# A change to a kernel

A Trainium2 kernel in raw Bass. Each change is traced through the code before it is run; then its result is given, and at the end why.

## The inputs

The reference program's inputs, by name, type and shape:

~~~text
x: float32 [1250, 1024]
src: int32 [20000]
dst: int32 [20000]
edge_weight: float32 [20000]
L0_gnn_wenc: float32 [500, 1024]
L0_gnn_benc: float32 [500]
L0_gnn_wdec: float32 [1024, 500]
L0_gnn_bdec: float32 [1024]
L0_gnn_conv_weight: float32 [500, 500]
L0_gnn_lin_weight: float32 [500, 500]
L0_ffn_rhs: float32 [1024, 1024]
L1_gnn_W1: float32 [1024, 512]
L1_gnn_b1: float32 [512]
L1_gnn_Wg: float32 [4, 1024, 1]
L1_gnn_bg: float32 [4, 1]
L1_ffn_W_r: float32 [1024, 1024]
L1_ffn_W_k: float32 [1024, 1024]
L1_ffn_W_v: float32 [1024, 1024]
L1_ffn_mu_r: float32 [1024]
L1_ffn_mu_k: float32 [1024]
~~~

## The kernel

This version passes the check below. Parts that the changes do not touch are left out, as marked.

~~~python
from contextlib import ExitStack
import concourse.bass as bass
from concourse import mybir
F32 = mybir.dt.float32
BF16 = mybir.dt.bfloat16
F32R = mybir.dt.float32r
I32 = mybir.dt.int32
I16 = mybir.dt.int16
ALU = mybir.AluOpType
ACT = mybir.ActivationFunctionType
AX = mybir.AxisListType
N, D, E = 1250, 1024, 20000
TN = 125
NT = N // TN
CH = E // TN
EMB = 500
MB = EMB // TN
KD = D // 128
H = 512
STEPS = 4
W = 22
NWIN = -(-N // W)
PADN = 1275
HALF = 512
MAGIC = float(3 << 22)
EPS = 1e-5
COLS = [(0, 418), (418, 416), (834, 416)]
RING = 5
PARTS = 3 * NT
SLOTS = 4
DENSE = 3 * MB * KD + NT * MB
X_PARTS = [(0, 1), (1, 2), (3, 7)]
GROUPS = [(0, 4), (4, 4), (8, 2)]
HALVES = 2
HT = NT // HALVES
HN = HT * TN
BLOCKS = 3 * KD
HP = HN + 1
HGROUPS = [(0, 314), (314, 312)]
REAL = [(0, 314), (314, 311)]
OPERAND = [0, 1, 1, 0]
MIX_AT = {5: (0, 1, 2), 6: (3, 4, 5), 7: (6, 7)}
STORES = [(0, 4), (4, 6), (6, 8)]
ARENA = 52360
SPLIT = 35744
def group_end(n):
    return KD * min(n + 1, 12) + MB * max(n + 1 - 12, 0)
def build(nc, x, src, dst, edge_w, wenc_t, benc, wdec_t, bdec, conv, lin_t, rhs, W1, b1, Wg, bg,
          W_ffn, mu_r, mu_k, out):
    with ExitStack() as ctx:
        def sem(name):
            return ctx.enter_context(nc.semaphore(name))
        def sb(name, shape, dt=F32):
            return ctx.enter_context(nc.sbuf_tensor(name, shape, dt))
        arena_low = sb("arena_low", [128, SPLIT])
        arena_high = sb("arena_high", [128, ARENA - SPLIT])
        arena_base = nc.sbuf_base - 4 * ARENA
        def own(name, off, shape, dt=F32R):
            return nc.alloc_sbuf_tensor_at(name, shape, dt, offset=arena_base + 4 * off)
        def aligned(off):
            return -(-off // 8) * 8
        def at(off, n, rows=TN):
            if off + n <= SPLIT:
                return arena_low[0:rows, off:off + n]
            return arena_high[0:rows, off - SPLIT:off - SPLIT + n]
        def tiles(off, a, b, rows=TN):
            return at(off, a * b, rows).rearrange("p (a b) -> p a b", b=b)
        edges = tiles(0, 2 * NT, PADN)
        counts = edges[:, NT:2 * NT, :]
        X = tiles(0, NT, D)
        o_tail = NT * D
        assert PADN >= N + W
        raw2 = [at(o_tail + b * D, D, 128) for b in range(2)]
        xT = tiles(o_tail, KD, TN, 128)
        o_a = aligned(2 * NT * PADN)
        xlnT = tiles(o_a, KD, N, 128)
        h2 = tiles(o_a, NT, EMB)
        qT = at(o_a, NT * KD * TN // 2, 128).bitcast(BF16).rearrange("p (t k n) -> p t k n", t=NT, k=KD)
        counts16 = at(NT * PADN, NT * N // 2).bitcast(I16).rearrange("p (s n) -> p s n", n=N)
        g_lo = own("g_lo", NT * PADN + NT * N // 2, [128, NT, H])
        g_hi = own("g_hi", o_a, [128, NT, H])
        o_b = aligned(o_a + NT * H)
        houtT = tiles(o_b, MB, N)
        state = own("state", o_b, [128, NT, H], F32)[0:TN]
        o_c = aligned(o_b + NT * H)
        assert o_c == SPLIT
        wenc = tiles(o_c, KD, EMB, 128)
        wdec = tiles(o_c, MB, D)
        w1 = tiles(o_c, KD, H, 128)
        m_scratch = own("m_scratch", o_c, [128, RING, 4 * TN], F32)
        o_hi = aligned(o_c + RING * 4 * TN)
        o_lo = aligned(o_hi + RING * 4 * TN)
        m_hi = own("m_hi", o_hi, [128, RING, 4 * TN])
        m_lo = own("m_lo", o_lo, [128, RING, 4 * TN])
        diag = tiles(o_lo + RING * 4 * TN, NT, TN)
        o_d = o_c + KD * H
        hT = tiles(o_d, MB, N)
        qR = at(o_d, KD * D // 2, 128).bitcast(BF16).rearrange("p (k n) -> p k n", k=KD)
        o_e = aligned(o_d + NT * H)
        xin = [at(o_e + b * D, D) for b in range(2)]
        y = [at(o_e + (2 + b) * D, D) for b in range(2)]
        convw = tiles(o_e, MB, EMB)
        linw = tiles(o_e + 2 * D, MB, EMB)
        raw1 = [at(o_e + b * D, D, 128) for b in range(2)]
        qtile = [at(o_e + b * D // 2, D // 2).bitcast(BF16) for b in range(2)]
        b1_row = at(o_e, H)
        tmp = [at(o_e + D + b * H, H) for b in range(2)]
        o_f = aligned(o_e + 4 * D)
        bdec_row = at(o_f, D)
        rs_row = at(o_f + D, D, 128)
# ... lines 111 to 114 left out
        def columns(i, k=1):
            return at(o_f + i * CH, k * CH)
# ... lines 117 to 126 left out
        win_hot = at(o_e + 2 * D + SLOTS * 252, SLOTS * NT * W // 2).bitcast(BF16).rearrange("p (b w) -> p b w", b=SLOTS)
        w_raw = [own(f"w_raw{b}", o_tail + b * D, [128, D], F32) for b in range(2)]
        o_xop = [aligned(o_tail + 2 * D), o_a]
        x_hi = [own(f"x_hi{b}", o_xop[b], [128, KD, HP]) for b in range(2)]
        x_lo = [own(f"x_lo{b}", aligned(o_xop[b] + KD * HP), [128, KD, HP]) for b in range(2)]
        o_mixed = aligned(o_xop[0] + 2 * KD * HP)
# ... lines 133 to 141 left out
        prod = [at(o_f + D + b * HN, HN, 128) for b in range(2)]
        assert o_mixed + 2 * HP <= o_w[0] and o_w[0] + D <= o_a
        assert o_xop[1] + 2 * KD * HP <= SPLIT and o_mixt + 2 * HN <= o_e + 2 * D
        assert aligned(o_e + 2 * D) + 2 * D <= o_f and o_w[1] + D <= ARENA
        ident = sb("ident", [128, 128])
        identb = sb("identb", [128, 128], BF16)
# ... lines 148 to 162 left out
        linv = sb("linv", [128, NT])
        magic = sb("magic", [128, 2])
        dot_a = sb("dot_a", [128, NT])
        dot_b = sb("dot_b", [128, NT])
        bias_b = sb("bias_b", [128, STEPS * NT])
        bg_row = sb("bg_row", [128, STEPS])
        mu = sb("mu", [128, 4, KD])
        ps = ctx.enter_context(nc.psum_tensor("ps", [128, 8, HALF], F32))
        def bank(i, n=HALF, rows=TN, o=0):
            return ps[0:rows, i, o:o + n]
        def tile_of(a, t):
            return a[:, bass.ds(t, 1), :].rearrange("p a d -> p (a d)")
        ld_edges, ld_enc, ld_conv, ld_lin, ld_dec = (sem("ld_edges"), sem("ld_enc"), sem("ld_conv"),
                                                       sem("ld_lin"), sem("ld_dec"))
        ld_x = [sem("ld_x0"), sem("ld_x1")]
        ld_X = [sem(f"ld_X{i}") for i in range(len(X_PARTS))]
        ld_raw1 = [sem("ld_raw1_0"), sem("ld_raw1_1")]
        ld_raw2 = [sem("ld_raw2_0"), sem("ld_raw2_1")]
        ld_w1, ld_b1, ld_small, ld_bdec = sem("ld_w1"), sem("ld_b1"), sem("ld_small"), sem("ld_bdec")
        ld_wg = [sem("ld_wg0"), sem("ld_wg1")]
        ld_block = [sem("ld_block0"), sem("ld_block1")]
        consts = sem("consts")
        matrices_zero, plain_ready, part01_ready, part2_ready, deg_rows = (
            sem("matrices_zero"), sem("plain_ready"), sem("part01_ready"), sem("part2_ready"), sem("deg_rows"))
        ln_var, ln_std, ln_step, ln_out = sem("ln_var"), sem("ln_std"), sem("ln_step"), sem("ln_out")
        turned, turned_out = sem("turned"), sem("turned_out")
        prep, prep_max, npass_set, window_set = sem("prep"), sem("prep_max"), sem("npass_set"), sem("window_set")
        hot_ready, chunk_sum, chunk_added, edges_done = (sem("hot_ready"), sem("chunk_sum"), sem("chunk_added"),
                                                         sem("edges_done"))
        deg_sum, deg_col, deg_root, dis_set = sem("deg_sum"), sem("deg_col"), sem("deg_root"), sem("dis_set")
        counts_set = sem("counts_set")
        mm, mm_out = sem("mm"), sem("mm_out")
        dec_mm, dec_out, xb_ready = sem("dec_mm"), sem("dec_out"), sem("xb_ready")
        rabs, rmax, rmax_all, rscale, rmul, rround, rq = (sem("rabs"), sem("rmax"), sem("rmax_all"), sem("rscale"), sem("rmul"),
                                                    sem("rround"), sem("rq"))
        q_step, q_rounded, q_turned, q_copied = sem("q_step"), sem("q_rounded"), sem("q_turned"), sem("q_copied")
        int_mm, int_scaled, x2_ready = sem("int_mm"), sem("int_scaled"), sem("x2_ready")
        g0_mm, g0_out, g0_added, dots = sem("g0_mm"), sem("g0_out"), sem("g0_added"), sem("dots")
        bias_set, diag_set, a_row, tanh_out = sem("bias_set"), sem("diag_set"), sem("a_row"), sem("tanh_out")
        m_set, hi_set, lo_set, g_hi_set, g_lo_set = (sem("m_set"), sem("hi_set"), sem("lo_set"), sem("g_hi_set"),
                                                     sem("g_lo_set"))
        slot_free, g_mm, g_out, x3_ready = sem("slot_free"), sem("g_mm"), sem("g_out"), sem("x3_ready")
        mu_set, part_mix, mix_set, x_hi_set, x_lo_set = (sem("mu_set"), sem("part_mix"), sem("mix_set"),
                                                         sem("x_hi_set"), sem("x_lo_set"))
        half_turned, half_copied, col_set = sem("half_turned"), sem("half_copied"), sem("col_set")
        zero_col = sem("zero_col")
        w_hi_set, w_lo_set, block_mm = sem("w_hi_set"), sem("w_lo_set"), sem("block_mm")
        relu_set = sem("relu_set")
        gate_set, act_set, act_hi_set, act_lo_set = (sem("gate_set"), sem("act_set"), sem("act_hi_set"),
                                                     sem("act_lo_set"))
        prod_set, turned_back, y_out = sem("prod_set"), sem("turned_back"), sem("y_out")
        stored = sem("stored")
        x_t = x.rearrange("(t p) d -> p t d", p=TN)
        out_t = out.rearrange("(t p) d -> p t d", p=TN)
        rhs_t = rhs.rearrange("(k p) n -> p k n", p=128)
        NG = 12 + NT + 12
        NM = STEPS * PARTS
        part_list = [(g, t0, cnt, s) for g, (t0, cnt) in enumerate(GROUPS) for s in range(NT)]
        block = ctx.enter_context(nc.Block())
        @block.sync
        def _(sp):
# ... lines 224 to 231 left out
            sp.dma_start(benc_c[0:TN, :], benc).then_inc(ld_enc, 16)
            sp.dma_start(bg_row[0:TN, :], bg.partition_broadcast(TN)).then_inc(ld_small, 16)
            sp.dma_start(mu[:, 0, :], mu_r).then_inc(ld_small, 16)
            sp.dma_start(mu[:, 1, :], mu_k).then_inc(ld_small, 16)
            sp.wait_ge(ln_out, NT)
            sp.dma_start(convw, conv.rearrange("(k p) m -> p k m", p=TN)).then_inc(ld_conv, 16)
            sp.wait_ge(edges_done, 1)
            sp.dma_start(linw, lin_t.rearrange("(k p) m -> p k m", p=TN)).then_inc(ld_lin, 16)
            sp.dma_start(bdec_row, bdec.partition_broadcast(TN)).then_inc(ld_bdec, 16)
            sp.wait_ge(mm, 12)
            sp.dma_start(wdec, wdec_t.rearrange("(k p) m -> p k m", p=TN)).then_inc(ld_dec, 16)
            sp.wait_ge(mm, 12 + NT)
            for k in range(KD):
                if k >= 2:
                    sp.wait_ge(rmax, k - 1)
                sp.dma_start(raw1[k % 2], rhs_t[:, k, :]).then_inc(ld_raw1[k % 2], 16)
            sp.wait_ge(mm, NG)
            for i, (t0, k) in enumerate(X_PARTS):
                sp.dma_start(X[:, t0:t0 + k, :], x_t[:, t0:t0 + k, :]).then_inc(ld_X[i], 16)
            for k in range(KD):
                if k >= 2:
                    sp.wait_ge(rq, k - 1)
                sp.dma_start(raw2[k % 2], rhs_t[:, k, :]).then_inc(ld_raw2[k % 2], 16)
            sp.wait_ge(dec_mm, 2 * NT)
            sp.dma_start(w1, W1.rearrange("(k p) m -> p k m", p=128)).then_inc(ld_w1, 16)
            sp.wait_ge(q_turned, NT)
            sp.dma_start(b1_row, b1.partition_broadcast(TN)).then_inc(ld_b1, 16)
            sp.wait_ge(xb_ready, NT)
            sp.dma_start(wg_row[0], Wg[0].partition_broadcast(TN)).then_inc(ld_wg[0], 16)
            sp.wait_ge(int_scaled, 2 * NT)
            sp.dma_start(wg_row[1], Wg[1].partition_broadcast(TN)).then_inc(ld_wg[1], 16)
            sp.wait_ge(g0_out, NT)
            for b in range(2):
                sp.dma_start(w_raw[b][:], W_ffn[b]).then_inc(ld_block[b], 16)
            for k in range(2, STEPS):
                sp.wait_ge(dots, 2 * NT * (k - 1))
                sp.dma_start(wg_row[k % 2], Wg[k].partition_broadcast(TN)).then_inc(ld_wg[k % 2], 16)
            def load_weights(half, first):
                with sp.Fori(first, BLOCKS - 1, 2) as i:
                    for b in range(2):
                        sp.wait_ge(w_lo_set, half * BLOCKS + i + b - 1)
                        sp.dma_start(w_raw[b][:], W_ffn[bass.ds(i + b, 1)].rearrange("a p m -> p (a m)")
                                     ).then_inc(ld_block[b], 16)
            def store(half, d0, d1):
                sp.wait_ge(y_out, 2 * (half * KD + d1))
                nodes, columns = slice(half * HT, (half + 1) * HT), slice(d0 * 128, d1 * 128)
                sp.dma_start(out_t[:, nodes, columns], X[:, nodes, columns]).then_inc(stored, 16)
            load_weights(0, 2)
# ... lines 280 to 285 left out
        def _(pool):
# ... lines 287 to 296 left out
            pool.iota(iota[:], [[1, NT * W]], base=0, channel_multiplier=0,
                      allow_small_or_imprecise_dtypes=True).then_inc(consts, 1)
            pool.iota(win_start[:], [[W, NWIN]], base=0, channel_multiplier=0,
                      allow_small_or_imprecise_dtypes=True).then_inc(consts, 1)
            pool.wait_ge(prep, 3)
            pool.partition_all_reduce(reduced, extremes, TN, bass.bass_isa.ReduceOp.max).then_inc(prep_max, 1)
# ... lines 303 to 313 left out
            pool.wait_ge(edges_done, 1)
            pool.tensor_tensor(deg_sum_rows, counts[:, 0, 0:N], counts[:, 1, 0:N], ALU.add).then_inc(deg_rows, 1)
            for s in range(2, NT):
                pool.wait_ge(deg_rows, s - 1)
                pool.tensor_tensor(deg_sum_rows, deg_sum_rows, counts[:, s, 0:N], ALU.add).then_inc(deg_rows, 1)
            pool.wait_ge(rmax, KD)
            pool.wait_ge(counts_set, 2)
            pool.partition_all_reduce(inv_row, rs_row, 128, bass.bass_isa.ReduceOp.absmax).then_inc(rmax_all, 1)
            pool.wait_ge(ld_bdec, 16)
            pool.wait_ge(rscale, 2)
            for t in range(NT):
                for i, (t0, _) in enumerate(X_PARTS):
                    if t == t0:
                        pool.wait_ge(ld_X[i], 16)
                pool.tensor_tensor(X[:, t, :], X[:, t, :], bdec_row, ALU.add).then_inc(xb_ready, 1)
                if t < KD:
                    pool.wait_ge(ld_raw2[t % 2], 16 * (t // 2 + 1))
                    pool.tensor_tensor(raw2[t % 2], raw2[t % 2], inv_row, ALU.mult).then_inc(rmul, 1)
            with pool.Fori(0, NT) as t:
                pool.wait_ge(g0_out, t + 1)
                xt = X[:, bass.ds(t, 1), 0:H].rearrange("p a d -> p (a d)")
                pool.tensor_tensor(xt, xt, tile_of(state, t), ALU.add).then_inc(g0_added, 1)
            def low_part(k, p):
                m = slice(0, part_list[p][2] * TN)
                pool.wait_ge(hi_set, k * PARTS + p + 1)
                pool.tensor_tensor(m_lo[0:TN, p % RING, m], m_scratch[0:TN, p % RING, m],
                                   m_hi[0:TN, p % RING, m].bitcast(F32), ALU.subtract).then_inc(lo_set, 1)
            def low_weights(i, b):
                pool.wait_ge(w_hi_set, i + 1)
                pool.tensor_tensor(w_lo[b][:], w_raw[b][:], w_hi[b][:].bitcast(F32), ALU.subtract).then_inc(w_lo_set, 1)
            def add_state(t):
                pool.wait_ge(g_out, (STEPS - 1) * NT + t + 1)
                pool.tensor_tensor(X[:, t, H:D], X[:, t, H:D], state[:, t, :], ALU.add).then_inc(x3_ready, 1)
            with pool.Fori(0, STEPS - 1) as k:
                for p in range(PARTS):
                    low_part(k, p)
            for b in range(2):
# ... lines 351 to 361 left out
        def _(dve):
            def stats(xt, n):
                dve.bn_stats(st[0:TN, 0:6], xt[:, 0:HALF]).then_inc(ln_step, 1)
                dve.bn_stats(st[0:TN, 6:12], xt[:, HALF:D]).then_inc(ln_step, 1)
                dve.wait_ge(ln_step, n * 3 + 2)
                dve.bn_aggr(mv[0:TN, :], st[0:TN, :]).then_inc(ln_var, 1)
                dve.wait_ge(ln_std, n + 1)
                dve.reciprocal(rstd[0:TN, :], std[0:TN, :]).then_inc(ln_step, 1)
                dve.wait_ge(ln_step, n * 3 + 3)
            def normalise(dst_ap, xt):
                dve.tensor_scalar(dst_ap, xt, mv[0:TN, 0:1], rstd[0:TN, :],
                                  ALU.subtract, ALU.mult).then_inc(ln_out, 1)
            dve.wait_ge(consts, 10)
            count = [0]
            def then(ins):
                count[0] += 1
                ins.then_inc(prep, 1)
                dve.wait_ge(prep, count[0])
# ... lines 380 to 414 left out
            def hots(c, b):
                dve.tensor_scalar(lo_hot[:, b, 3, 0:TN], iota[0:TN, 0:TN], src_lo[:, bass.ds(c, 1)], None,
                                  ALU.is_equal).then_inc(plain_ready, 1)
                dve.tensor_scalar(win_hot[:, b, :], iota[0:TN, :], key[:, bass.ds(c, 1)], None,
                                  ALU.is_equal).then_inc(hot_ready, 1)
            start_regs = [dve.alloc_register(f"start{b}") for b in range(SLOTS)]
            def windows_of(c, n):
                dve.reg_load(start_regs[0:n], base_i[0:1, bass.ds(c, n)])
                return [dve.snap(r, min_val=0, max_val=N - 1) for r in start_regs[0:n]]
            def add_chunk(start, b, i, first=False):
                dve.wait_ge(chunk_sum, i + 1)
                if not first:
                    dve.wait_ge(chunk_added, i)
                window = edges[:, :, bass.ds(start, W)]
                dve.tensor_tensor(window, bank(4 + b, 2 * NT * W).rearrange("p (a w) -> p a w", w=W),
                                  window, ALU.add).then_inc(chunk_added, 1)
# ... lines 431 to 434 left out
                def step(ins):
                    in_pass[0] += 1
                    ins.then_inc(window_set, 1)
                    dve.wait_ge(window_set, j * 9 + in_pass[0])
# ... lines 439 to 485 left out
            for t in range(NT):
# ... lines 487 to 498 left out
                dve.tensor_reduce(amax[0:TN, :], y[t % 2], AX.X, ALU.max,
                                  apply_absolute_value=True).then_inc(q_step, 1)
                dve.wait_ge(q_step, 3 * t + 1)
                dve.tensor_scalar(lscale[0:TN, t:t + 1], amax[0:TN, :], 1e-12, 1.0 / 127.0, ALU.max,
# ... lines 503 to 505 left out
            def dot_products(gt, k, t):
                for i, (dot, junk) in enumerate(((dot_a, tmp[0]), (dot_b, tmp[1]))):
                    dve.tensor_tensor_reduce(junk, gt, wg_row[k % 2][:, i * H:(i + 1) * H], 1.0, 0.0,
                                             ALU.mult, ALU.add, dot[0:TN, t:t + 1]).then_inc(dots, 1)
            def integer_tile(t):
                if t > 2:
                    dve.wait_ge(dots, 2 * t - 4)
                for h in range(2):
                    dve.wait_ge(int_mm, 2 * t + h + 1)
                    if t:
                        dve.wait_ge(x2_ready, 2 * t + h - 1)
                    dve.scalar_tensor_tensor(tmp[h], bank(h), lscale[0:TN, t:t + 1],
                                             rs_row[0:TN, h * HALF:(h + 1) * HALF], ALU.mult,
                                             ALU.mult).then_inc(int_scaled, 1)
                    dve.wait_ge(int_scaled, 2 * t + h + 1)
                    xh = X[:, t, h * HALF:(h + 1) * HALF]
                    dve.tensor_tensor(xh, xh, tmp[h], ALU.add).then_inc(x2_ready, 1)
                dve.wait_ge(x2_ready, 2 * t + 2)
                stats(X[:, t, :], t + 2 * NT)
                dve.wait_ge(turned, 2 * NT + 2 * t)
                normalise(y[1], X[:, t, :])
            def graph_input(t):
                dve.wait_ge(g0_mm, t + 1)
                dve.tensor_tensor(state[:, t, :], bank(4), b1_row, ALU.add).then_inc(g0_out, 1)
                dve.wait_ge(g0_out, t + 1)
                dve.wait_ge(x2_ready, 2 * min(t + 3, NT))
                dve.wait_ge(dots, 2 * t)
                dot_products(state[:, t, :], 0, t)
            dve.wait_ge(ld_wg[0], 16)
            dve.wait_ge(ld_b1, 16)
            dve.wait_ge(q_rounded, 2 * NT)
            integer_tile(0)
            integer_tile(1)
            for t in range(2, NT):
                integer_tile(t)
                graph_input(t - 2)
            graph_input(NT - 2)
            graph_input(NT - 1)
            def bias_and_diag(k, t0, cnt):
                dve.wait_ge(dots, 2 * (NT * k + t0 + cnt))
                dve.tensor_scalar(bias_b[0:TN, k * NT + t0:k * NT + t0 + cnt], dot_b[0:TN, t0:t0 + cnt], bg_row[0:TN, k:k + 1], None,
                                  ALU.add).then_inc(bias_set, 1)
                for t in range(t0, t0 + cnt):
                    dve.tensor_scalar(diag[:, t, :], ident[0:TN, 0:TN], dot_a[0:TN, t:t + 1], None,
                                      ALU.mult).then_inc(diag_set, 1)
            def matrix_part(k, p):
                g, t0, cnt, s = part_list[p]
                dve.wait_ge(tanh_out, k * PARTS + p + 1)
                m = m_scratch[0:TN, p % RING, 0:cnt * TN]
                dve.tensor_tensor(m, m, counts16[:, s, t0 * TN:(t0 + cnt) * TN], ALU.mult).then_inc(m_set, 1)
            def low_state(k, t):
                dve.wait_ge(g_hi_set, k * NT + t + 1)
                dve.scalar_tensor_tensor(g_lo[0:TN, t, :], state[:, t, :], dis_c[0:TN, t:t + 1],
                                         g_hi[0:TN, t, :].bitcast(F32), ALU.mult, ALU.subtract).then_inc(g_lo_set, 1)
            def new_state(k, g):
                t0, cnt = GROUPS[g]
                if k == 0 and g == 0:
                    dve.wait_ge(g0_added, NT)
                for t in range(t0, t0 + cnt):
                    if t < t0 + cnt - 1:
                        dve.wait_ge(g_mm, k * (NT - len(GROUPS)) + t - g + 1)
                    else:
                        dve.wait_ge(slot_free, k * PARTS + (g + 1) * NT)
                    dve.scalar_tensor_tensor(state[:, t, :], bank(t % 5), dis_c[0:TN, t:t + 1], state[:, t, :],
                                             ALU.mult, ALU.add).then_inc(g_out, 1)
            def next_inputs(k, g):
                t0, cnt = GROUPS[g]
                if k + 1 < STEPS:
                    dve.wait_ge(ld_wg[(k + 1) % 2], 16 * ((k + 1) // 2 + 1))
                    for t in range(t0, t0 + cnt):
                        dve.wait_ge(g_out, k * NT + t + 1)
                        dve.wait_ge(dots, 2 * ((k + 1) * NT + t))
                        dot_products(state[:, t, :], k + 1, t)
                    bias_and_diag(k + 1, t0, cnt)
            dve.wait_ge(ld_small, 48)
            for t0, cnt in GROUPS:
                bias_and_diag(0, t0, cnt)
# ... lines 583 to 597 left out
            def last_norm(c):
                dve.wait_ge(x3_ready, c + 1)
                stats(X[:, c, :], c + 3 * NT)
                if c:
                    dve.wait_ge(half_turned, 2 * c)
                normalise(yl, X[:, c, :])
            def mix(m):
                which, k = m // KD % 2, m % KD
                dve.wait_ge(part_mix, m + 1)
                if m >= 2:
                    dve.wait_ge(x_lo_set, m - 1)
                dve.scalar_tensor_tensor(mixed[m % 2][:, 0:HN], xl[:, k, 1:HN + 1], mu[:, which, k:k + 1], mixt[m % 2],
                                         ALU.mult, ALU.add).then_inc(mix_set, 1)
            def low_mix(m):
                k, b = m % KD, OPERAND[m // KD]
                dve.wait_ge(x_hi_set, m + 1)
                dve.tensor_tensor(x_lo[b][:, k, :], mixed[m % 2], x_hi[b][:, k, :].bitcast(F32),
                                  ALU.subtract).then_inc(x_lo_set, 1)
            def low_act(j):
                d, (c0, cn), b = j // 2 % KD, HGROUPS[j % 2], j // (2 * KD)
                dve.wait_ge(act_hi_set, j + 1)
                dve.tensor_tensor(x_lo[b][:, d, c0:c0 + cn], mixed[j % 2][:, 0:cn],
                                  x_hi[b][:, d, c0:c0 + cn].bitcast(F32), ALU.subtract).then_inc(act_lo_set, 1)
            def add_back(n):
                half, d = divmod(n, KD)
                dve.wait_ge(turned_back, n + 1)
                col = slice(d * 128, (d + 1) * 128)
                for t0, cnt, b in ((0, 4, 4), (4, HT - 4, 5)):
                    xt = X[:, half * HT + t0:half * HT + t0 + cnt, col]
                    dve.tensor_tensor(xt, xt, bank(b, cnt * 128).rearrange("p (t f) -> p t f", t=cnt),
                                      ALU.add).then_inc(y_out, 1)
# ... lines 629 to 678 left out
        def _(act):
            def root(n):
                act.wait_ge(ln_var, n + 1)
                act.activation(std[0:TN, :], mv[0:TN, 1:2], ACT.Sqrt, bias=eps[0:TN, :]).then_inc(ln_std, 1)
            act.wait_ge(consts, 10)
            for t in range(NT):
                root(t)
                for half in range(2):
                    act.wait_ge(turned, 2 * t + half + 1)
                    act.activation(xlnT[:, 4 * half:4 * half + 4, t * TN:(t + 1) * TN],
                                   bank(2 * (t % 2) + half, 4 * TN, 128).rearrange("p (k n) -> p k n", k=4),
                                   ACT.Copy).then_inc(turned_out, 1)
            def weigh(c, b, i):
                act.wait_ge(plain_ready, i + 1)
                for p in range(2):
                    last = act.activation(lo_hot[:, b, p, 0:TN], lo_hot[:, b, 3, 0:TN], ACT.Copy,
                                          scale=w_part[:, p, bass.ds(c, 1)])
                last.then_inc(part01_ready, 1)
            def group_out(n):
                act.wait_ge(mm, n + 1)
                if n < 12:
                    c0, cn = COLS[n // MB]
                    m = n % MB
                    act.activation(hT[:, m, c0:c0 + cn], bank(n % 4, cn), ACT.Sigmoid,
                                   bias=benc_c[0:TN, m:m + 1]).then_inc(mm_out, 1)
                else:
                    act.activation(h2[:, n - 12, :], bank(n % 4, EMB), ACT.Copy).then_inc(mm_out, 1)
            act.wait_ge(ld_enc, 32)
            n = 0
# ... lines 708 to 722 left out
            for m in range(MB):
                if m == 1:
                    act.wait_ge(deg_col, 1)
                    act.activation(deg_c[0:TN, :], deg_c[0:TN, :], ACT.Sqrt).then_inc(deg_root, 1)
                for i, (c0, cn) in enumerate(COLS):
                    if m == 0:
                        for k in range(3 * i, min(3 * i + 3, KD)):
                            act.wait_ge(ld_raw1[k % 2], 16 * (k // 2 + 1))
                            act.activation(raw1[k % 2], raw1[k % 2], ACT.Abs).then_inc(rabs, 1)
                    act.wait_ge(mm, n + 1)
                    act.activation(houtT[:, m, c0:c0 + cn], bank(n % 4, cn), ACT.Copy).then_inc(mm_out, 1)
                    n += 1
            def round_tile(t):
                b = t % 2
                act.wait_ge(q_step, 3 * t + 3)
                act.activation(y[b], y[b], ACT.Identity, bias=magic[0:TN, 0:1],
                               scale=linv[0:TN, t:t + 1]).then_inc(q_rounded, 1)
                act.wait_ge(q_rounded, 2 * t + 1)
                if t >= 2:
                    act.wait_ge(q_turned, t - 1)
                act.activation(qtile[b], y[b], ACT.Identity, bias=magic[0:TN, 1:2]).then_inc(q_rounded, 1)
            def round_rhs(k):
                act.wait_ge(rmul, k + 1)
                act.activation(raw2[k % 2], raw2[k % 2], ACT.Identity, bias=magic[:, 0:1]).then_inc(rround, 1)
                act.wait_ge(rround, k + 1)
                act.activation(qR[:, k, :], raw2[k % 2], ACT.Identity, bias=magic[:, 1:2]).then_inc(rq, 1)
            def q_copy(t):
                act.wait_ge(q_turned, t + 1)
                turned_q = ps[:, 4, :].bitcast(BF16)[:, 0:KD * 126].rearrange("p (k n) -> p k n", k=KD)
                act.activation(qT[:, t, :, :], turned_q[:, :, 0:TN], ACT.Copy).then_inc(q_copied, 1)
            root(NT)
            for t in range(NT):
                round_tile(t)
                if t + 1 < NT:
                    root(t + NT + 1)
                if t < KD:
                    round_rhs(t)
                q_copy(t)
            def x_copy(t, first=False):
                for half in range(2):
                    if not first:
                        act.wait_ge(g0_mm, t)
                    act.wait_ge(turned, 2 * NT + 2 * t + half + 1)
                    act.activation(xT[:, 4 * half:4 * half + 4, :],
                                   bank(2 + half, 4 * TN, 128).rearrange("p (k n) -> p k n", k=4),
                                   ACT.Copy).then_inc(turned_out, 1)
            act.wait_ge(rq, KD)
            root(2 * NT)
            root(2 * NT + 1)
            x_copy(0, first=True)
            with act.Fori(1, NT - 1) as t:
                root(t + 2 * NT + 1)
                x_copy(t)
            x_copy(NT - 1)
            def high_weights(i):
                if i >= 2:
                    act.wait_ge(block_mm, 2 * (i - 1))
                act.wait_ge(ld_block[i % 2], 16 * (i // 2 + 1))
                act.activation(w_hi[i % 2][:], w_raw[i % 2][:], ACT.Copy).then_inc(w_hi_set, 1)
            def high_part(k, p, first):
                m = slice(0, part_list[p][2] * TN)
                if p >= RING or not first:
                    act.wait_ge(slot_free, k * PARTS + p - RING + 1)
                act.wait_ge(m_set, k * PARTS + p + 1)
                act.activation(m_hi[0:TN, p % RING, m], m_scratch[0:TN, p % RING, m], ACT.Copy).then_inc(hi_set, 1)
            def step(k, first):
                for p, (g, t0, cnt, s) in enumerate(part_list):
                    if g == 0:
                        if not first:
                            act.wait_ge(g_out, k * NT + s - NT + 1)
                            act.wait_ge(slot_free, k * PARTS + s - NT + 1)
                        act.activation(g_hi[0:TN, s, :], state[:, s, :], ACT.Copy,
                                       scale=dis_c[0:TN, s:s + 1]).then_inc(g_hi_set, 1)
                        for i, (first_source, _) in enumerate(GROUPS):
                            if s == first_source:
                                act.wait_ge(bias_set, k * len(GROUPS) + i + 1)
                    if s == 0:
                        act.wait_ge(a_row, k * len(GROUPS) + g + 1)
                    if p >= RING or not first:
                        act.wait_ge(lo_set, k * PARTS + p - RING + 1)
                    act.activation(m_scratch[0:TN, p % RING, 0:cnt * TN], bank(5 + g, cnt * TN), ACT.Tanh,
# ... lines 804 to 813 left out
            def half_copy(c):
                j = c % HT
                for i in range(2):
                    act.wait_ge(half_turned, 2 * c + i + 1)
                    act.activation(xl[:, 4 * i:4 * i + 4, 1 + j * TN:1 + (j + 1) * TN],
                                   bank(6 + i, 4 * TN, 128).rearrange("p (k n) -> p k n", k=4),
                                   ACT.Copy).then_inc(half_copied, 1)
            def mix_term(m):
                which, k = m // KD % 2, m % KD
                if m >= 2:
                    act.wait_ge(mix_set, m - 1)
                act.activation(mixt[m % 2], xl[:, k, 0:HN], ACT.Copy,
                               scale=mu[:, 2 + which, k:k + 1]).then_inc(part_mix, 1)
            def high_mix(m):
                k, b = m % KD, OPERAND[m // KD]
                act.wait_ge(mix_set, m + 1)
                act.activation(x_hi[b][:, k, :], mixed[m % 2], ACT.Copy).then_inc(x_hi_set, 1)
            root(3 * NT)
            act.wait_ge(slot_free, NM)
# ... lines 833 to 846 left out
            for half in range(HALVES):
# ... lines 848 to 864 left out
                def high_act(j):
                    d, (c0, cn) = j // 2 % KD, HGROUPS[j % 2]
                    act.wait_ge(act_set, j + 1)
                    act.activation(x_hi[half][:, d, c0:c0 + cn], mixed[j % 2][:, 0:cn],
                                   ACT.Copy).then_inc(act_hi_set, 1)
                for j in range(first, first + 2 * KD):
                    if j % 2 == 0:
# ... lines 872 to 882 left out
                for d in range(KD):
# ... lines 884 to 887 left out
                    if half == 0:
                        if d == 0:
                            act.wait_ge(mix_set, 2 * KD)
                            act.activation(xl[:, :, 0], xl[:, :, HN], ACT.Copy).then_inc(col_set, 1)
                            act.wait_ge(col_set, 2)
                        if d < HT:
# ... lines 894 to 900 left out
        def _(pe):
            def turn(tile, banks, done):
                for half in range(2):
                    for k in range(4):
                        f = 4 * half + k
                        t = pe.transpose(bank(banks[half], TN, 128, k * TN), tile[:, f * 128:(f + 1) * 128],
                                         ident[0:TN, 0:TN])
                    t.then_inc(done, 1)
            pe.wait_ge(consts, 10)
            for t in range(NT):
                b = t % 2
                pe.wait_ge(ln_out, t + 1)
                if t >= 2:
                    pe.wait_ge(turned_out, 2 * t - 2)
                turn(y[b], (2 * b, 2 * b + 1), turned)
            def chunk_product(b, i):
                pe.wait_ge(part01_ready, i + 1)
                pe.wait_ge(part2_ready, i + 1)
                pe.wait_ge(hot_ready, i + 1)
                for p in range(3):
                    pe.matmul(bank(4 + b, NT * W), lo_hot[:, b, p, 0:TN], win_hot[:, b, :],
                              start=(p == 0), stop=(p == 2), skip_group_check=True)
                pe.matmul(bank(4 + b, NT * W, TN, NT * W), lo_hot[:, b, 3, 0:TN], win_hot[:, b, :],
                          start=False, stop=True, skip_group_check=True).then_inc(chunk_sum, 1)
            def dense_product(i):
                if i < 12 * KD:
# ... lines 927 to 929 left out
                    if i == 0:
                        pe.wait_ge(ld_enc, 32)
                        pe.wait_ge(turned_out, 2 * NT)
                    if k == 0 and n >= 4:
                        pe.wait_ge(mm_out, n - 3)
                    last = pe.matmul(bank(n % 4, cn), wenc[:, k, m * TN:(m + 1) * TN],
                                     xlnT[:, k, c0:c0 + cn], start=(k == 0), stop=(k == KD - 1))
                    if k == KD - 1:
                        last.then_inc(mm, 1)
                else:
                    t, k = divmod(i - 12 * KD, MB)
# ... lines 941 to 948 left out
                    if k == MB - 1:
                        last.then_inc(mm, 1)
            for c in range(CH):
                if c >= SLOTS:
# ... lines 953 to 964 left out
            def degrees():
                pe.wait_ge(deg_rows, NT - 1)
                for t in range(NT):
                    last = pe.matmul(bank(4, 1, TN, t), deg_sum_rows[:, t * TN:(t + 1) * TN], ones[0:TN, 0:1],
                                     start=True, stop=True, skip_group_check=True)
                last.then_inc(deg_sum, 1)
            pe.wait_ge(edges_done, 1)
            n = 12 + NT
            pe.wait_ge(mm_out, n)
            for m in range(MB):
                for i, (c0, cn) in enumerate(COLS):
# ... lines 976 to 981 left out
                    for k in range(MB):
                        last = pe.matmul(bank(n % 4, cn), linw[:, k, m * TN:(m + 1) * TN], hT[:, k, c0:c0 + cn],
                                         start=False, stop=(k == MB - 1))
                    last.then_inc(mm, 1)
                    n += 1
                    if (m, i) == (1, 0):
                        degrees()
            def turn_q(t):
                pe.wait_ge(q_rounded, 2 * t + 2)
                if t:
                    pe.wait_ge(q_copied, t)
                for f in range(KD):
                    last = pe.transpose(ps[:, 4, :].bitcast(BF16)[:, f * 126:f * 126 + TN],
                                        qtile[t % 2][:, f * 128:(f + 1) * 128], identb[0:TN, 0:TN])
                last.then_inc(q_turned, 1)
            pe.wait_ge(ld_dec, 16)
            pe.wait_ge(mm_out, NG)
            for t in range(NT):
                for h in range(2):
                    if t >= 2:
                        pe.wait_ge(dec_out, 2 * (t - 2) + h + 1)
                    for k in range(MB):
                        last = pe.matmul(bank(2 * (t % 2) + h), houtT[:, k, t * TN:(t + 1) * TN],
                                         wdec[:, k, h * HALF:(h + 1) * HALF], start=(k == 0), stop=(k == MB - 1))
                    last.then_inc(dec_mm, 1)
                if t:
                    turn_q(t - 1)
            turn_q(NT - 1)
            def integer_product(t):
                pe.wait_ge(q_copied, t + 1)
                pe.wait_ge(int_scaled, 2 * t)
                for h in range(2):
                    for k in range(KD):
                        lhs = qT[:, bass.ds(t, 1), k, :].rearrange("p t n -> p (t n)")
                        last = pe.matmul(bank(h), lhs, qR[:, k, h * HALF:(h + 1) * HALF],
                                         start=(k == 0), stop=(k == KD - 1))
                    last.then_inc(int_mm, 1)
            def graph_input(t, first=False):
                pe.wait_ge(turned_out, 2 * NT + 2 * t + 2)
                if not first:
                    pe.wait_ge(g0_out, t)
                for k in range(KD):
                    last = pe.matmul(bank(4), xT[:, k, :], w1[:, k, :], start=(k == 0), stop=(k == KD - 1))
                last.then_inc(g0_mm, 1)
            def turn_x(t):
                pe.wait_ge(ln_out, 2 * NT + t + 1)
                pe.wait_ge(turned_out, 2 * NT + 2 * t)
                turn(y[1], (2, 3), turned)
            pe.wait_ge(rq, KD)
            pe.wait_ge(dec_out, 2 * NT)
            integer_product(0)
            integer_product(1)
            turn_x(0)
            pe.wait_ge(ld_w1, 16)
            integer_product(2)
            graph_input(0, first=True)
            turn_x(1)
            with pe.Fori(3, NT) as t:
                integer_product(t)
                graph_input(t - 2)
                turn_x(t - 1)
            graph_input(NT - 2)
            turn_x(NT - 1)
            graph_input(NT - 1)
            def target_row(k, g, first):
                t0, cnt = GROUPS[g]
                pe.wait_ge(diag_set, k * NT + t0 + cnt)
                if not first:
                    pe.wait_ge(tanh_out, (k - 1) * PARTS + (g + 1) * NT)
                for d in range(cnt):
                    last = pe.matmul(bank(5 + g, TN, TN, d * TN), ones[0:TN, 0:TN], diag[:, t0 + d, :],
                                     start=True, stop=True, skip_group_check=True)
                last.then_inc(a_row, 1)
            def group_sums(k, g, first):
                t0, cnt = GROUPS[g]
                for s in range(NT):
# ... lines 1058 to 1061 left out
                    for d in range(cnt):
                        t = t0 + d
                        if s == 0 and (t >= 5 or not first):
                            pe.wait_ge(g_out, k * NT + t - 4)
                        m = slice(d * TN, (d + 1) * TN)
                        for i, (lhs, rhs_s) in enumerate(((m_hi, g_hi), (m_hi, g_lo), (m_lo, g_hi))):
                            last = pe.matmul(bank(t % 5), lhs[0:TN, slot, m], rhs_s[0:TN, s, :],
                                             start=(s == 0 and i == 0), stop=(s == NT - 1 and i == 2))
                        if s == NT - 1 and d < cnt - 1:
                            last.then_inc(g_mm, 1)
                    last.then_inc(slot_free, 1)
            pe.wait_ge(g0_out, NT)
            for g in range(len(GROUPS)):
                target_row(0, g, True)
            group_sums(0, 0, True)
            group_sums(0, 1, True)
# ... lines 1078 to 1085 left out
            def turn_half(c):
                pe.wait_ge(ln_out, c + 3 * NT + 1)
                if c:
                    pe.wait_ge(half_copied, 2 * c)
                turn(yl, (6, 7), half_turned)
            def block(i, b, operand, bank_free, ready):
                pe.wait_ge(w_lo_set, i + 1)
                for g, (c0, cn) in enumerate(HGROUPS):
                    pe.wait_ge(*bank_free(g))
                    for k in range(KD):
# ... lines 1096 to 1098 left out
                        for j, (lhs, rhs_s) in enumerate(((w_hi, x_hi), (w_hi, x_lo), (w_lo, x_hi))):
                            last = pe.matmul(bank(2 * b + g, cn, 128), lhs[b][:, w],
                                             rhs_s[operand][:, k, c0:c0 + cn],
                                             start=(k == 0 and j == 0), stop=(k == KD - 1 and j == 2))
                    last.then_inc(block_mm, 1)
            def blocks(base, operand, out, count, before, ready):
                for d in range(2):
                    block(base + d, d, operand, lambda g: before(d, g), ready if d == 0 else None)
                with pe.Fori(2, KD - 1, 2) as d:
                    for b in range(2):
                        block(base + d + b, b, operand, lambda g: (out, count + 2 * (d + b - 2) + g + 1), None)
            def turn_back(n):
                pe.wait_ge(prod_set, 2 * n + 2)
                if n:
                    pe.wait_ge(y_out, 2 * n)
                for t in range(HT):
                    last = pe.transpose(bank(4 + t // 4, 128, TN, (t % 4) * 128),
                                        prod[n % 2][:, t * TN:(t + 1) * TN], ident[:, :])
                last.then_inc(turned_back, 1)
            pe.wait_ge(tanh_out, NM)
            for c in range(HT):
# ... lines 1120 to 1122 left out
                def banks_before(d, g):
                    if half == 0:
                        return g_out, STEPS * NT
                    return prod_set, count - 3 + 2 * d + g
# ... lines 1127 to 1131 left out
                    def value_banks(g):
                        if d < 2:
                            return relu_set, count + 2 * (KD - 2 + d) + g + 1
                        return prod_set, count + 2 * (d - 2) + g + 1
# ... lines 1136 to 1142 left out
def kernel(x, src, dst, edge_weight, L0_gnn_wenc, L0_gnn_benc, L0_gnn_wdec, L0_gnn_bdec, L0_gnn_conv_weight,
# ... lines 1144 to 1148 left out
    def chunks(a):
        return np.asarray(a).reshape(CH, TN).T
    def blocks(a, p):
        return np.asarray(a).reshape(-1, p).T
    def output_blocks(w):
        return np.asarray(w).reshape(KD, 128, KD, 128).transpose(0, 3, 2, 1).reshape(KD, 128, D)
# ... lines 1155 to 1166 left out
    args = {k: nc.dram_tensor(f"in_{k}", v.shape, mybir.dt.from_np(v.dtype), kind="ExternalInput").ap()
            for k, v in arrays.items()}
    args["out"] = nc.dram_tensor("out_x", (N, D), F32, kind="ExternalOutput").ap()
# ... lines 1170 to 1173 left out
~~~

## The check

Each version is built for the chip and then run in the instruction-level simulator with its race detector on. The run must end, and the outputs must be finite and agree with the reference within bounds. A version can fail by a data race, a semaphore race, a deadlock, NaN or inf, wrong values, a read of memory that it has not written, or a refusal by the build. The simulator fills memory that was never written with NaN and refuses most reads of bytes that still belong to an earlier tile.

## Change 1, to the kernel above

~~~diff
--- before.py
+++ after.py
@@ -71,7 +71,8 @@
         o_tail = NT * D
         assert PADN >= N + W
         raw2 = [at(o_tail + b * D, D, 128) for b in range(2)]
-        xT = tiles(o_tail, KD, TN, 128)
+        x1_hi = own("x1_hi", o_tail, [128, KD, TN])
+        x1_lo = own("x1_lo", aligned(o_tail + KD * TN), [128, KD, TN])
         o_a = aligned(2 * NT * PADN)
         xlnT = tiles(o_a, KD, N, 128)
         h2 = tiles(o_a, NT, EMB)
@@ -87,6 +88,8 @@
         wenc = tiles(o_c, KD, EMB, 128)
         wdec = tiles(o_c, MB, D)
         w1 = tiles(o_c, KD, H, 128)
+        w1_hi = own("w1_hi", NT * PADN + NT * N // 2, [128, KD, H])
+        w1_lo = own("w1_lo", o_c, [128, KD, H])
         m_scratch = own("m_scratch", o_c, [128, RING, 4 * TN], F32)
         o_hi = aligned(o_c + RING * 4 * TN)
         o_lo = aligned(o_hi + RING * 4 * TN)
@@ -196,6 +199,7 @@
         rabs, rmax, rmax_all, rscale, rmul, rround, rq = (sem("rabs"), sem("rmax"), sem("rmax_all"), sem("rscale"), sem("rmul"),
                                                     sem("rround"), sem("rq"))
         q_step, q_rounded, q_turned, q_copied = sem("q_step"), sem("q_rounded"), sem("q_turned"), sem("q_copied")
+        w1_hi_set, w1_lo_set, x1_lo_set = sem("w1_hi_set"), sem("w1_lo_set"), sem("x1_lo_set")
         int_mm, int_scaled, x2_ready = sem("int_mm"), sem("int_scaled"), sem("x2_ready")
         g0_mm, g0_out, g0_added, dots = sem("g0_mm"), sem("g0_out"), sem("g0_added"), sem("dots")
         bias_set, diag_set, a_row, tanh_out = sem("bias_set"), sem("diag_set"), sem("a_row"), sem("tanh_out")
@@ -253,7 +257,8 @@
                     sp.wait_ge(rq, k - 1)
                 sp.dma_start(raw2[k % 2], rhs_t[:, k, :]).then_inc(ld_raw2[k % 2], 16)
             sp.wait_ge(dec_mm, 2 * NT)
-            sp.dma_start(w1, W1.rearrange("(k p) m -> p k m", p=128)).then_inc(ld_w1, 16)
+            for k in range(KD):
+                sp.dma_start(w1[:, k, :], W1[k * 128:(k + 1) * 128, :]).then_inc(ld_w1, 16)
             sp.wait_ge(q_turned, NT)
             sp.dma_start(b1_row, b1.partition_broadcast(TN)).then_inc(ld_b1, 16)
             sp.wait_ge(xb_ready, NT)
@@ -329,6 +334,10 @@
                 if t < KD:
                     pool.wait_ge(ld_raw2[t % 2], 16 * (t // 2 + 1))
                     pool.tensor_tensor(raw2[t % 2], raw2[t % 2], inv_row, ALU.mult).then_inc(rmul, 1)
+            for k in range(KD):
+                pool.wait_ge(w1_hi_set, k + 1)
+                pool.tensor_tensor(w1_lo[:, k, :], w1[:, k, :], w1_hi[:, k, :].bitcast(F32),
+                                   ALU.subtract).then_inc(w1_lo_set, 1)
             with pool.Fori(0, NT) as t:
                 pool.wait_ge(g0_out, t + 1)
                 xt = X[:, bass.ds(t, 1), 0:H].rearrange("p a d -> p (a d)")
@@ -531,15 +540,25 @@
                 dve.wait_ge(x2_ready, 2 * min(t + 3, NT))
                 dve.wait_ge(dots, 2 * t)
                 dot_products(state[:, t, :], 0, t)
+            def low_input(t):
+                for half in range(2):
+                    dve.wait_ge(turned_out, 2 * NT + 2 * t + half + 1)
+                    part = slice(4 * half, 4 * half + 4)
+                    dve.tensor_tensor(x1_lo[:, part, :],
+                                      bank(2 + half, 4 * TN, 128).rearrange("p (k n) -> p k n", k=4),
+                                      x1_hi[:, part, :].bitcast(F32), ALU.subtract).then_inc(x1_lo_set, 1)
             dve.wait_ge(ld_wg[0], 16)
             dve.wait_ge(ld_b1, 16)
             dve.wait_ge(q_rounded, 2 * NT)
             integer_tile(0)
             integer_tile(1)
+            low_input(0)
             for t in range(2, NT):
                 integer_tile(t)
                 graph_input(t - 2)
+                low_input(t - 1)
             graph_input(NT - 2)
+            low_input(NT - 1)
             graph_input(NT - 1)
             def bias_and_diag(k, t0, cnt):
                 dve.wait_ge(dots, 2 * (NT * k + t0 + cnt))
@@ -763,9 +782,12 @@
                     if not first:
                         act.wait_ge(g0_mm, t)
                     act.wait_ge(turned, 2 * NT + 2 * t + half + 1)
-                    act.activation(xT[:, 4 * half:4 * half + 4, :],
+                    act.activation(x1_hi[:, 4 * half:4 * half + 4, :],
                                    bank(2 + half, 4 * TN, 128).rearrange("p (k n) -> p k n", k=4),
                                    ACT.Copy).then_inc(turned_out, 1)
+            for k in range(KD):
+                act.wait_ge(ld_w1, 16 * (k + 1))
+                act.activation(w1_hi[:, k, :], w1[:, k, :], ACT.Copy).then_inc(w1_hi_set, 1)
             act.wait_ge(rq, KD)
             root(2 * NT)
             root(2 * NT + 1)
@@ -1020,19 +1042,24 @@
                 pe.wait_ge(turned_out, 2 * NT + 2 * t + 2)
                 if not first:
                     pe.wait_ge(g0_out, t)
+                pe.wait_ge(x1_lo_set, 2 * t + 2)
                 for k in range(KD):
-                    last = pe.matmul(bank(4), xT[:, k, :], w1[:, k, :], start=(k == 0), stop=(k == KD - 1))
+                    for i, (lhs, w) in enumerate(((x1_hi, w1_hi), (x1_hi, w1_lo), (x1_lo, w1_hi))):
+                        last = pe.matmul(bank(4), lhs[:, k, :], w[:, k, :], start=(k == 0 and i == 0),
+                                         stop=(k == KD - 1 and i == 2))
                 last.then_inc(g0_mm, 1)
-            def turn_x(t):
+            def turn_x(t, first=False):
                 pe.wait_ge(ln_out, 2 * NT + t + 1)
-                pe.wait_ge(turned_out, 2 * NT + 2 * t)
+                if not first:
+                    pe.wait_ge(turned_out, 2 * NT + 2 * t)
+                    pe.wait_ge(x1_lo_set, 2 * t)
                 turn(y[1], (2, 3), turned)
             pe.wait_ge(rq, KD)
             pe.wait_ge(dec_out, 2 * NT)
             integer_product(0)
             integer_product(1)
-            turn_x(0)
-            pe.wait_ge(ld_w1, 16)
+            turn_x(0, first=True)
+            pe.wait_ge(w1_lo_set, KD)
             integer_product(2)
             graph_input(0, first=True)
             turn_x(1)
~~~

### Trace

1. Hunks in order.
 - Layout: `xT` becomes `x1_hi` (float offset 10240, 1000 floats) and `x1_lo` (11240). `w1_hi` is at 12750 + 6250 = 19000 with 4096 floats. `w1_lo` is at `o_c` = 35744, the bytes of `w1`.
 - Semaphores: `w1_hi_set`, `w1_lo_set`, `x1_lo_set` are added.
 - SP: one W1 DMA becomes eight, each adding 16 to `ld_w1`.
 - Pool: eight subtractions into `w1_lo` after the xb loop.
 - DVE: `low_input(t)` reads banks 2 and 3 and writes `x1_lo`.
 - ACT: `x_copy` writes `x1_hi`; eight copies into `w1_hi` wait on `ld_w1`.
 - PE: three products per k in `graph_input`; `turn_x` gains `x1_lo_set`; `ld_w1` is replaced by `w1_lo_set` >= 8.

2. Space and aliases. `x1_hi` covers 10240..11240 and `x1_lo` 11240..12240, inside the 10240..12288 of `raw2`. The last `raw2` reader is `round_rhs(7)`, and ACT has `act.wait_ge(rq, KD)` before `x_copy(0)`. DVE reaches `x1_lo` only after `turned_out` 21, which that copy raises. `w1_hi` covers 19000..23096; `counts16` ends at 19000 and `xlnT` starts at 25504, so it touches neither. The old fp32 `counts` lay there. Pool waits `counts_set` >= 2 before the rhs reduction, whose chain through `rscale` and `rmul` precedes `round_rhs` on ACT, hence the new ACT loop. The writer of `counts_set` is in left-out lines. Later `g_lo` (from 19000) is written by `low_state`, which follows DVE's wait for `g0_mm` 10, so the last read of `w1_hi` is done.

3. W1 in place. `w1_lo[:, k, :] = w1[:, k, :] - w1_hi[:, k, :]` has output exactly on its first input, all in SBUF, which is legal for Pool. ACT has finished reading slice k by `w1_hi_set` >= k+1. PE waits `w1_lo_set` >= 8 before the first `graph_input`, and Pool had to see all eight `w1_hi_set`, so both operands are written. `wdec` at the same place is released by `sp.wait_ge(dec_mm, 2 * NT)`.

4. The DMA count. SP issues, with no wait between:
 `sp.dma_start(w1[:, k, :], W1[...]).then_inc(ld_w1, 16)` for k = 0..7.
 ACT runs `act.wait_ge(ld_w1, 16 * (k + 1))`, then reads `w1[:, k, :]`.
 Does value 16 mean slice 0 has landed? Each slice is [128, 512] fp32, so k = 16 engines and each engine posts a +1 after its own share. With all eight in flight, engines 0..7 may have finished slices 0 and 1 while engines 8..15 have finished none: the semaphore reads 16 and half of slice 0 is absent. The Trainium skill's DMA page states exactly this hazard for two DMAs in flight on one semaphore, and says completion is not FIFO per issuing engine. For a middle trip, k = 3 waits for 64, which contributions of slices 4..7 can help reach. Only the final trip, 128, is the full sum and is unambiguous.

5. Does another wait cover slices 0..6? The previous ACT work is `q_copy(9)`, which waits `q_turned` >= 10. SP's loads start after `dec_mm` 20, and PE issues `turn_q(8)` and `turn_q(9)` after that; nothing in this chain waits for a load. ACT can therefore reach the loop with all eight in flight. The printed loads elsewhere avoid this form: `ld_raw1`, `ld_raw2` and `ld_block` use one semaphore per buffer and reissue after the consumer, `ld_X` has one per part, and `ld_enc` and `ld_small` are waited on at their full sums in the printed waits. Nothing closes the seven intermediate waits. They can be met by different increments, and ACT's read of slice k would then be unordered with its write.

6. PSUM banks 2 and 3. In `x_copy(t)` ACT reads bank 2, then bank 3. DVE reads bank 2 only after `turned_out` 20+2t+1 and bank 3 after 20+2t+2, so the two never read one bank together. PE refills them in `turn_x(t+1)` after `turned_out` 20+2t+2 and `x1_lo_set` 2t+2. For t = 0 the dropped wait, `turned_out` 20, was already met by PE at `i == 0` of `dense_product`. The decoder's products in banks 2 and 3 are covered by `dec_out` 20. `low_input` has one PSUM input and one SBUF input, writing SBUF, which is legal.

7. Reuse of `x1_hi` and `x1_lo`. For t = 1, `x_copy(1)` waits `g0_mm` >= 1; PE's `graph_input(0)` had waited `x1_lo_set` >= 2, so DVE's read of `x1_hi` is finished too. `low_input(1)` waits for `turned_out` 23 and 24, raised by that copy, so PE has finished with the old `x1_lo`. At t = 9 the same holds with `g0_mm` 9.

8. Can the loop lock? First: DVE tiles 0 and 1, then `low_input(0)`; tile 1's statistics need `root(21)`, which ACT issues before `x_copy(0)`. PE does `turn_x(0)`, product 2, `graph_input(0)` with `x1_lo_set` 2, `turn_x(1)`; DVE tile 2 waits `turned` 24, satisfied. Middle, PE t = 5: `graph_input(3)` needs `x1_lo_set` 8, from `low_input(3)`, run by DVE at its t = 4; product 5 needs `int_scaled` 10, from DVE tile 4, earlier still. Last: PE `graph_input(8)`, `turn_x(9)`, `graph_input(9)`; DVE `graph_input(8)`, `low_input(9)`, `graph_input(9)`. `turn_x(9)` needs `x1_lo_set` 18, from DVE t = 9. No cycle appears. The wait on `w1_lo_set` needs Pool past its xb loop, whose `rmul`/`rq` partners precede the new ACT loop.

9. Arithmetic. The flags start bank 4 only at k = 0, i = 0 and stop at k = 7, i = 2; one accumulation group is open there. hi·hi + hi·lo + lo·hi drops only lo·lo.

10. Weighing. Layout, banks, reuse and order all close. The fault is `ld_w1`: eight unordered DMAs on one semaphore with waits at 16, 32, ..., 112. The ambiguity exists on every schedule as a property of the wait, while stale data is only possible on some. The forecast is that the race check objects to the semaphore first, with the data race on `w1` as its consequence.

Verdict before the run: it fails with a semaphore race (chance of passing: 9 in 100).

### Result

The version failed with a semaphore race.

~~~text
SemaphoreRace: Activation (I-3570) waits for semaphore $114 ld_w1 >= 16, which can be met by SP (I-139) (incremented it to 16) and also by SP (I-146) (incremented it to 128): on hardware the wait may pass after either.
~~~

## Trying a fix

Steps 4 and 5 already find it: SP's eight slice loads share `ld_w1` in flight, so ACT's wait for 16 may be met by the load counted to 16 (I-139) or by the one counted to 128 (I-146). The repair must wait only for 128, the full sum, before ACT's first copy.

~~~diff
--- before.py
+++ after.py
@@ -786,6 +786,6 @@
                                    bank(2 + half, 4 * TN, 128).rearrange("p (k n) -> p k n", k=4),
                                    ACT.Copy).then_inc(turned_out, 1)
+            act.wait_ge(ld_w1, 16 * KD)
             for k in range(KD):
-                act.wait_ge(ld_w1, 16 * (k + 1))
                 act.activation(w1_hi[:, k, :], w1[:, k, :], ACT.Copy).then_inc(w1_hi_set, 1)
             act.wait_ge(rq, KD)
~~~

The sum 8 * 16 = 128 needs every increment of all eight loads, so no load can stand in for another and every slice has landed before ACT reads it. SP issues the loads after `dec_mm` 20 without needing the new ACT loop, so the longer wait closes no cycle. The remaining risk is a fault the first message hid, in the reuse of the bytes at 19000 or in `x1_lo_set`; the trace finds both ordered. Chance of passing: 89 in 100.

The patched version passed the check.

The pass confirms that the full sum orders the eight loads before ACT's copies; the patched version was not run on a chip. The fault is cured with more order than needed: `w1_hi[:, 0, :]` now waits for slice 7, so ACT's copies no longer overlap the loads, while Pool still follows slice by slice. "The repair must wait only for 128" is too strong: a semaphore per slice, each waited on at 16, would also do. The forecast's "the trace finds both ordered" rests, for the bytes at 19000, on the left-out writer of `counts_set`.

## Why change 1 failed

The deciding rule is on the Trainium skill's DMA page: a DMA's 16 is a sum of +1 posts from engines that finish independently, so a partial sum over several DMAs in flight names none of them. Before the change, one W1 load and `pe.wait_ge(ld_w1, 16)` made 16 the full count.

A chip could be harmed too: by that page ACT could copy stale parts of a slice into `w1_hi`. This version was not run on a chip.

The trace in hindsight. The forecast of a semaphore race was right. Step 4 decided it, and step 5 confirmed that no other wait covers the loads. The message confirms the ambiguity for the wait at 16; the stale read of `w1` that steps 4 and 10 add follows from the DMA page but is not shown by the run, which reported no data race. The patched version keeps the layout, the banks, the reuse of `x1_hi` and `x1_lo`, and the loop order of steps 2, 3 and 6 to 8, and it passes. Step 2 leaned on the left-out writer of `counts_set` and said so.

To carry over. When several DMAs that share a semaphore are issued without waits between them, as when one load is split, check every wait on that semaphore: only the sum of all increments shows that a given piece has landed. A wait for a single piece is safe with that piece's own semaphore, or when the later DMAs are issued only after that wait has passed.
